# Rescheduling the blocked RNN input product (sums, splits, products) and packing its reload into `xin`

A Trainium2 kernel in raw Bass, reviewed for correctness before it was run.

## The reference

~~~python
import numpy as np
import jax
import jax.numpy as jnp
def _softmax(x, axis=-1):
    return jax.nn.softmax(x, axis=axis)
def _gelu(x):
    return jax.nn.gelu(x, approximate=True)
def _silu(x):
    return jax.nn.silu(x)
def _sigmoid(x):
    return jax.nn.sigmoid(x)
def _layernorm(x, axis=-1, eps=1e-05):
    m = jnp.mean(x, axis=axis, keepdims=True)
    v = jnp.var(x, axis=axis, keepdims=True)
    return (x - m) / jnp.sqrt(v + eps)
def _scatter_add(tgt, idx, src, axis=0):
    return tgt.at[idx].add(src)
def _segment_sum(src, seg, n):
    return jax.ops.segment_sum(src, seg, n)
kernel_name = 'mk_cond_resid_d2_seqx_r2_a05498'
def setup_inputs(seed: int=0):
    np.random.seed(seed)
    _w = jnp.asarray
    def _rec_inputs():
        import jax
        import jax.numpy as jnp
        _rk = jax.random.key(seed)
        x = -0.000125 + 0.9999 * jax.random.normal(jax.random.fold_in(_rk, 1), (32, 128, 512), jnp.float32)
        _lenS = 128 - jax.random.randint(jax.random.fold_in(_rk, 7), (32,), 0, max(1, 128 // 4) + 1, jnp.int32)
        _lenS2 = 128 - jax.random.randint(jax.random.fold_in(_rk, 8), (32,), 0, max(1, 128 // 4) + 1, jnp.int32)
        cond_1024 = -0.00493535 + 1.00056 * jax.random.normal(jax.random.fold_in(_rk, 11), (32, 512), jnp.float32)
        return (x, cond_1024)
    x, cond_1024 = _rec_inputs()
    def _L0_cond_setup():
        import jax, jax.numpy as jnp
        import numpy as np
        N, T, D, H = (64, 256, 512, 512)
        key = jax.random.key(seed)
        k1, k2, k3, k4 = jax.random.split(key, 4)
        x = jax.random.normal(k1, (N, T, D), dtype=jnp.float32)
        h0 = jax.random.normal(k2, (N, H), dtype=jnp.float32)
        Wx = jax.random.normal(k3, (D, H), dtype=jnp.float32) / np.sqrt(D)
        Wh = jax.random.normal(k4, (H, H), dtype=jnp.float32) / np.sqrt(H)
        b = jnp.zeros((H,), dtype=jnp.float32)
        return {'x': x, 'h0': h0, 'Wx': Wx, 'Wh': Wh, 'b': b}
    _L0_cond_all = _L0_cond_setup()
    _L0_cond_in = {k: v for k, v in _L0_cond_all.items() if k in ('Wx', 'Wh', 'b')}
    del _L0_cond_all
    def _L1_cond_setup():
        import jax, jax.numpy as jnp
        import numpy as np
        import math
        N, T, D, H = (64, 256, 512, 512)
        key = jax.random.key(seed)
        k1, k2, k3, k4 = jax.random.split(key, 4)
        x = jax.random.normal(k1, (N, T, D), dtype=jnp.float32)
        h0 = jax.random.normal(k2, (N, H), dtype=jnp.float32)
        Wx = jax.random.normal(k3, (D, 4 * H), dtype=jnp.float32) / math.sqrt(D)
        Wh = jax.random.normal(k4, (H, 4 * H), dtype=jnp.float32) / math.sqrt(H)
        b = jnp.zeros((4 * H,), dtype=jnp.float32)
        return {'x': x, 'h0': h0, 'Wx': Wx, 'Wh': Wh, 'b': b}
    _L1_cond_all = _L1_cond_setup()
    _L1_cond_in = {k: v for k, v in _L1_cond_all.items() if k in ('Wx', 'Wh', 'b')}
    del _L1_cond_all
    return {'x': x, 'cond_1024': cond_1024, 'L0_cond_Wx': _L0_cond_in['Wx'], 'L0_cond_Wh': _L0_cond_in['Wh'], 'L0_cond_b': _L0_cond_in['b'], 'L1_cond_Wx': _L1_cond_in['Wx'], 'L1_cond_Wh': _L1_cond_in['Wh'], 'L1_cond_b': _L1_cond_in['b']}
def reference(x, cond_1024, L0_cond_Wx, L0_cond_Wh, L0_cond_b, L1_cond_Wx, L1_cond_Wh, L1_cond_b):
    import jax
    import jax.numpy as jnp
    def _L0_cond_ref(x, h0, Wx, Wh, b):
        import jax, jax.numpy as jnp
        import numpy as np
        N, T, D, H = (64, 256, 512, 512)
        xW = jnp.einsum('ntd,dh->nth', x, Wx) + b
        xW_t = jnp.swapaxes(xW, 0, 1)
        def step(prev_h, xw):
            next_h = jnp.tanh(prev_h @ Wh + xw)
            return (next_h, next_h)
        _, h_t = jax.lax.scan(step, h0, xW_t)
        return jnp.swapaxes(h_t, 0, 1)
    def _L1_cond_ref(x, h0, Wx, Wh, b):
        import jax, jax.numpy as jnp
        import numpy as np
        import math
        N, T, D, H = (64, 256, 512, 512)
        Hdim = h0.shape[1]
        xW = jnp.einsum('ntd,dg->ntg', x, Wx) + b
        def step(carry, xw_t):
            prev_h, prev_c = carry
            a = xw_t + prev_h @ Wh
            i = jax.nn.sigmoid(a[:, :Hdim])
            f = jax.nn.sigmoid(a[:, Hdim:2 * Hdim])
            o = jax.nn.sigmoid(a[:, 2 * Hdim:3 * Hdim])
            g = jnp.tanh(a[:, 3 * Hdim:])
            next_c = f * prev_c + i * g
            next_h = o * jnp.tanh(next_c)
            return ((next_h, next_c), next_h)
        c0 = jnp.zeros_like(h0)
        _, hs = jax.lax.scan(step, (h0, c0), jnp.swapaxes(xW, 0, 1))
        return jnp.swapaxes(hs, 0, 1)
    x = x + _L0_cond_ref(x, cond_1024, L0_cond_Wx, L0_cond_Wh, L0_cond_b)
    x = x + _L1_cond_ref(x, cond_1024, L1_cond_Wx, L1_cond_Wh, L1_cond_b)
    return x
_drawn_inputs = setup_inputs
def setup_inputs(seed=0):
    import zlib
    import numpy as np
    out = dict(_drawn_inputs(seed))
    spreads = {'L0_cond_b': (0.0, 0.1), 'L1_cond_b': (0.0, 0.295)}
    factors = {}
    for name, (base, spread) in spreads.items():
        noise = np.random.default_rng([zlib.crc32(name.encode()), seed]).standard_normal(out[name].shape)
        drawn = base * np.exp(spread * noise) if base else spread * noise
        out[name] = jnp.asarray(drawn.astype(out[name].dtype))
    for name, factor in factors.items():
        out[name] = (out[name] * factor).astype(out[name].dtype)
    return out
~~~

## The kernel before

This version passed the check below.

Parts that the change does not touch are left out, as marked.

~~~python
from contextlib import ExitStack
import concourse.bass as bass
from concourse import mybir
ALU = mybir.AluOpType
ACT = mybir.ActivationFunctionType
F32 = mybir.dt.float32
F16 = mybir.dt.float16
BF16 = mybir.dt.bfloat16
I32 = mybir.dt.int32
P = 128
TG = 4
DMA = 16
LAG = 7
NX = 8
N0 = 2
S1 = 6
G1 = S1 // TG
S2 = 20
G2 = S2 // TG
S3 = 120
R0 = 14
RG = R0 // TG
RS = R0 + 2
XQ = 6
GX = 2 * XQ
def rnn_lstm_kernel(nc, x, h0, WxR, WhR, bR, WxL, WhL, bL, out):
    B, T, D = x.shape
    H = WhR.shape[0]
    J = H // P
    G = WhL.shape[1] // H
    GH = G * H
    GU = G * P
    NG = T // TG
    assert D == H and B * J == P and TG * B == P and J == TG and GU == 512 and B == 32
    ctx = ExitStack()
    with ctx:
        def sb(name, shape, dt=F32):
            return ctx.enter_context(nc.sbuf_tensor(name, shape, dt))
        def bank(name):
            return ctx.enter_context(nc.psum_tensor(name, [P, 512], F32))
        def sem(name):
            return ctx.enter_context(nc.semaphore(name))
# ... lines 43 to 99 left out
        OF_H, OF_X = 0, 1
        X_PEAK = 7
        R_PEAK = 8 + NG
# ... lines 103 to 113 left out
        HALF = 2 * P
# ... lines 115 to 244 left out
        END = T + LAG
        EXCHANGE_R = 0
        EXCHANGE = {OF_H: 1, OF_X: 2}
        R_SCALE_AT = 1
        R_STEPS_AT = 2
        SCALE_AT = {OF_H: 5, OF_X: 9}
        ROW_SCALE_AT = 8
        BATCHES = [(G1, 3), (4, 4), (8, 4)] + [(g, 2) for g in range(GX, NG, 2)]
        BY_PRODUCT = 3
        BATCH_AT = [SCALE_AT[OF_X], 12] + [TG * g - 6 for g, _ in BATCHES[2:BY_PRODUCT]] + [TG * g - 15 for g, _ in BATCHES[BY_PRODUCT:]]
        PRODUCT_AT, TRANSFER_AT = BATCH_AT[1:BY_PRODUCT], BATCH_AT[BY_PRODUCT:]
        EXCHANGE_BEHIND = {BATCHES[i][0] - 6: i for i in range(BY_PRODUCT, len(BATCHES))}
        TURN_X_AT = {2: 1}
        TURN_X_AT.update({4 * g - 4: g for g in range(3, GX)})
        PEAK_AT = {4 * g - 19: [g] for g in range(8, NG)}
        W_LOW_AT = {6: [(OF_H, 0), (OF_H, 1)], 7: [(OF_H, 2), (OF_H, 3)], 9: [(OF_X, 0)], 10: [(OF_X, 1)], 11: [(OF_X, 3)]}
        W_LOW_LATE_AT = {10: [(OF_X, 2)]}
        R_LOW_AT = {5: OF_X, 13: OF_H}
        PEAK_ON_ACT_AT = {3: [1], 7: [2], 8: [3], 9: [4], 10: [5, 6, 7]}
        W_BOUND_AT = {1: [(OF_H, 0)], 2: [(OF_H, 1)], 3: [(OF_H, 2)], 4: [(OF_H, 3)], 6: [(OF_X, 0)], 7: [(OF_X, 1), (OF_X, 2)], 8: [(OF_X, 3)]}
        W_HIGH_AT = {5: [(OF_H, 0)], 6: [(OF_H, 1), (OF_H, 2)], 7: [(OF_H, 3)], 9: [(OF_X, 1), (OF_X, 2)], 10: [(OF_X, 3)]}
        W_HIGH_LATE_AT = {8: [(OF_X, 0)]}
        R_HIGH_AT = {5: OF_X, 11: OF_H}
        X16_AT = {12: RG}
        X16_AT.update({4 * g - 2: g for g in range(RG + 1, GX)})
        XW_AT = {27: (0, 1), 28: (2,), 29: (3, 4), 30: (5,), 31: (6, 7)}
        XW_HALVES_AT = {32: (0, 1), 33: (2, 3)}
        BIAS_X_AT = 30
        X_ORDER = (1, 5, 6, 2, 7, 3, 4)
        LAST_PRODUCTS = 8
        STEP_0_AT = {2: [0], 3: [1], 4: [2], 5: [3]}
        Y_SCALE_AT = {6: 0, 7: 1}
        Y_HALVES_AT = {11: G1}
        Y_HALVES_AT.update({4 * g + 4: g for g in range(G1 + 1, G2)})
        T_ORDER = (1, 3, 2, 4)
        T_MADE_AT = {14 + i: range(3 * i, min(32, 3 * i + 3)) for i in range(11)}
        T_HIGH_AT = {k: [(T_ORDER[i // 2], i % 2)] for i, k in enumerate((17, 18, 19, 21, 22, 23, 24, 25))}
        T_LOW_AT = T_HIGH_AT
        TURN_FIRST = range(R0, S2 + LAG - 1)
        CONST_AT = 23
        W_STEPS = 5
        X_STEPS = 4
        R_STEPS = 6
# ... lines 288 to 296 left out
        IN_PAIRS = S2 + LAG - 1
        LAST_PAIR = (T - S2) // 2 - 1
# ... lines 299 to 375 left out
        def load_x(eng, g):
            for j, src in enumerate(sliced_dram(x, g * TG)):
                eng.dma_start(xb[g % NX][quarter(j), :, :], src).then_inc(x_in[g % NX], DMA)
        @block.sync
        def _(sp):
# ... lines 381 to 400 left out
            def peaks_to_row(i):
                first, count = BATCHES[i]
                sp.wait_ge(x_peaked, first + count - G1)
                if i == BY_PRODUCT:
                    sp.wait_ge(t_split, 8)
                wait(sp, row_reduced, i - BY_PRODUCT)
                sp.dma_start(peak_row,
                             peaks[:, X_PEAK + first:X_PEAK + first + count]).then_inc(row_loaded, DMA)
            def peaks_to_all(i):
                n = i - BY_PRODUCT
                sp.wait_ge(row_reduced, n + 1)
                wait(sp, scale_step, X_STEPS * (i - 1) + 1 if n > 0 else 0)
                sp.dma_start(peak_wide[:, :], peak_largest.unsqueeze(1).broadcast_to([1, P, 1])).then_inc(wide_loaded, DMA)
            def spread_bias_x():
                sp.wait_ge(t_split, 4)
                sp.dma_start(bias_x, bR.rearrange("(o n) -> o n", o=1).broadcast_to([P, H])).then_inc(bias_x_loaded, DMA)
            def x_inputs(q, half):
                sp.wait_ge(x_out, 2 * (q - XQ) + half + 1)
                sp.wait_ge(xin_zeroed, 1)
                if q > XQ:
                    sp.wait_ge(r_seeded, seeds_of_r(8 * (q - 1) + 4 * half + 3))
                for t in range(TG):
                    for j in range(J):
                        sp.dma_start(xin[quarter(j), 4 * half + t, 0, :],
                                     x_wide[half][quarter(t), j * P:(j + 1) * P]).then_inc(xin_loaded[half], DMA)
            for g in range(NG - 1):
                if g == 3:
                    spread_bias_x()
                if g % 2 == 0 and XQ <= g // 2 + 1 < NG // 2:
                    x_inputs(g // 2 + 1, 1)
                if g % 2 == 1 and XQ <= (g + 3) // 2 < NG // 2:
                    x_inputs((g + 3) // 2, 0)
                if g in EXCHANGE_BEHIND:
                    peaks_to_row(EXCHANGE_BEHIND[g])
                    peaks_to_all(EXCHANGE_BEHIND[g])
                sp.wait_ge(out_done, TG * (g + 1))
                for j, dst in enumerate(sliced_dram(out, g * TG)):
                    sp.dma_start(dst, xb[g % NX][quarter(j), :, :]).then_inc(stored, DMA)
                if g + NX < NG:
                    sp.wait_ge(stored, DMA * J * (g + 1))
                    load_x(sp, g + NX)
            sp.wait_ge(out_done, T - 1)
            for j, dst in enumerate(sliced_dram(out, T - TG)):
                sp.dma_start(dst[:, 0:TG - 1, :], xb[(NG - 1) % NX][quarter(j), 0:TG - 1, :]).then_inc(stored, DMA)
            sp.wait_ge(out_done, T)
            for j in (0, 1):
# ... lines 447 to 450 left out
        def _(pool):
# ... lines 452 to 463 left out
            def add_y(r):
                g, t = group(r)
                if t == 0:
                    x_loaded(pool, g)
                    x_is_turned(pool, g)
                    wait(pool, x_peaked, g + 1 - G1)
                pool.wait_ge(rnn_h, r + 1)
                nc.gpsimd.tensor_tensor(xb[g % NX][:, t, :], xb[g % NX][:, t, :], h_r[r % 2][:, :], ALU.add).then_inc(y_done, 1)
# ... lines 472 to 533 left out
            def wxr_piece(i):
# ... lines 535 to 540 left out
                pool.wait_ge(xw_whole, J)
                wait(pool, xw_made, i - J)
                v = xw.rearrange("p (c k h n) -> p c k h n", c=2, k=2, h=2)
                out, a, b = {1: ((0, 0), (0, 1), (0, 0)), 3: ((0, 1), (1, 0), (0, 1)),
                             2: ((1, 0), (1, 0), (0, 0)), 4: ((1, 1), (1, 1), (1, 0))}[T_ORDER[i - J]]
                nc.gpsimd.tensor_tensor(v[:, out[0], :, out[1], :], v[:, a[0], :, a[1], :], v[:, b[0], :, b[1], :],
                                        ALU.subtract).then_inc(xw_made, 1)
            def bias_x_difference():
                pool.wait_ge(bias_x_loaded, DMA)
                nc.gpsimd.tensor_tensor(bias_x[:, HALF:2 * HALF], bias_x[:, HALF:2 * HALF], bias_x[:, 0:HALF],
                                        ALU.subtract).then_inc(bias_x_done, 1)
            def zeros_beside_xin():
                pool.wait_ge(xw_split, J)
                nc.gpsimd.memset(xin[:, :, :, :], 0.0).then_inc(xin_zeroed, 1)
            def x_sum(q, n):
                top, bottom = x_row(2 * q), x_row(2 * q + 1)
                done = 4 * (q - XQ)
                def block(i):
                    return x_sums[:, (i - 1) * HALF:i * HALF]
                if n == 1:
                    pool.wait_ge(xg_turned, 2 * (q - XQ) + 2)
                    wait(pool, xs_split, 4 * (q - XQ))
                else:
                    pool.wait_ge(xs_summed, done + (1, 3, 2).index(n) if n != 4 else done + 3)
                a, b, op = {1: (bottom[:, 0:HALF], bottom[:, HALF:2 * HALF], ALU.add),
                            3: (top[:, 0:HALF], bottom[:, 0:HALF], ALU.subtract),
                            2: (block(1), top[:, 0:HALF], ALU.subtract),
                            4: (top[:, HALF:2 * HALF], block(2), ALU.subtract)}[n]
                nc.gpsimd.tensor_tensor(block(n), a, b, op).then_inc(xs_summed, 1)
            for k in range(END):
                if k == T:
                    y_in_blocks(T - 2)
                if 0 <= k - LAG < T - 1:
                    add_out(k - LAG)
                if R0 <= k < RS:
                    add_bias_r16(k)
                for i in T_MADE_AT.get(k, []):
                    t_piece(i)
                if k == CONST_AT:
                    constants()
                if S2 <= k - 2 < T - 2 and k % 2 == 0:
                    y_in_blocks(k - 2)
                if k < T:
                    add_yT(k)
                    add_y(k)
                for i in XW_AT.get(k, []):
                    wxr_piece(i)
                if k == BIAS_X_AT:
                    bias_x_difference()
                if k == max(XW_HALVES_AT) + 1:
                    zeros_beside_xin()
                if ahead(k, 12) is not None:
                    x_sum(ahead(k, 12), 1)
                    x_sum(ahead(k, 12), 3)
                if ahead(k, 11) is not None:
                    x_sum(ahead(k, 11), 2)
                    x_sum(ahead(k, 11), 4)
        @block.scalar
        def _(act):
            act.dma_start(h0n[:, :], h0.rearrange("b (j u) -> j b u", j=J)).then_inc(s_h0, DMA)
            act.dma_start(bias_rows_r, bR.rearrange("(j u) -> j u", j=J)).then_inc(s_bias_r, DMA)
            act.dma_start(bias_rows_l.rearrange("j (g u) -> j g u", g=G),
                          bL.rearrange("(g j u) -> j g u", g=G, j=J)).then_inc(s_bias_l, DMA)
            act.wait_ge(ones_done, 1)
            nc.scalar.activation(table_first[:, :], ones[:, 0:1], ACT.Sigmoid)
            act.wait_ge(bias_mm, 1)
# ... lines 607 to 614 left out
            def x16_hi(g):
# ... lines 616 to 619 left out
                nc.scalar.activation(x16[0][g % 2][:, :, :], xT[g % 2][:, :, :, :].rearrange("p k t b -> p k (t b)"), ACT.Copy,
                                     scale=g_scale_r[:, OF_X, g:g + 1]).then_inc(x16_high, 1)
            def y_scale(g):
                first, end = N0 if g == 0 else 0, min(TG, S1 - TG * g)
# ... lines 624 to 637 left out
            def y_pair_hi(s):
# ... lines 639 to 642 left out
                act.wait_ge(t_split, 4)
                wait(act, pair_mm, (s - S2) // 2 - 3)
                nc.scalar.activation(y_pair(yS[0][g % 2], t), y_pair_f32(g, t), ACT.Copy,
                                     scale=g_scale[:, OF_X, g:g + 1]).then_inc(y_high, 1)
# ... lines 647 to 712 left out
            def other_half_out(r):
                g, t = group(r)
                act.wait_ge(rnn_mm, r + 1)
                wait(act, rnn_pre, r - 1 - R0)
                nc.scalar.activation(xr[r % 2][0:64, :], ps_r[r % 2][64:128, P:2 * P], ACT.Copy, scale=unscale_r[64:128, g:g + 1])
                nc.scalar.activation(xr[r % 2][64:128, :], ps_r[r % 2][0:64, P:2 * P], ACT.Copy,
# ... lines 719 to 725 left out
                g, t = group(r)
                act.wait_ge(rnn_pre, r - 1 - R0)
                group_scales(act, g)
                if r == RS:
                    act.wait_ge(bias_r_zeros, 1)
                nc.scalar.activation(ps_r[r % 2][:, 0:2 * P], bias_r_0[:, :], ACT.Copy,
                                     scale=g_inverses[:, 3, g:g + 1]).then_inc(r_seeded, 1)
            def seed_xin(r):
                act.wait_ge(rnn_pre, r - 1 - R0)
                act.wait_ge(xin_loaded[r % 8 // TG], DMA * J * TG * (r // 8 - XQ + 1))
                nc.scalar.activation(ps_r[r % 2][:, 0:2 * P], xin[:, r % 8, :, :].rearrange("p z u -> p (z u)"),
                                     ACT.Copy).then_inc(r_seeded, 1)
            def wxr_high(k):
                act.wait_ge(xw_made, 4)
                act.wait_ge(t_split, 8)
                chunk = slice(k * H, (k + 1) * H)
                nc.scalar.activation(tx[0][:, chunk], xw[:, chunk], ACT.Copy).then_inc(xw_high, 1)
            def x_rows_high(q):
                act.wait_ge(xg_turned, 2 * (q - XQ) + 2)
                group_scales(act, 2 * q)
                if q == XQ:
                    input_product_done(act, S2 - 1)
                    act.wait_ge(y_split, G2 - G1)
                else:
                    x_products_done(act, q - 1, 4)
                scale = g_scale_r[:, OF_X, 2 * q:2 * q + 1]
                nc.scalar.activation(xs_top[0], x_row(2 * q), ACT.Copy, scale=scale).then_inc(xs_high, 1)
                nc.scalar.activation(xs_22[0], x_row(2 * q + 1)[:, HALF:2 * HALF], ACT.Copy, scale=scale).then_inc(xs_high, 1)
            def x_sums_high(q, i):
                act.wait_ge(xs_summed, 4 * (q - XQ + 1))
                cols = slice(i * 2 * HALF, (i + 1) * 2 * HALF)
                nc.scalar.activation(xs_sums[0][:, cols], x_sums[:, cols], ACT.Copy,
                                     scale=g_scale_r[:, OF_X, 2 * q:2 * q + 1]).then_inc(xs_high, 1)
            def seed_xa(q):
                act.wait_ge(bias_x_done, 1)
                if q == XQ:
                    act.wait_ge(x_bank_written, 1)
                nc.scalar.activation(ps_x[0][:, 0:HALF], bias_x[:, 0:HALF], ACT.Copy,
                                     scale=g_inverses[:, 3, 2 * q:2 * q + 1]).then_inc(xa_seeded, 1)
# ... lines 765 to 767 left out
            def copy_xm1(q):
                x_products_done(act, q, 1)
                nc.scalar.activation(ps_x[0][:, HALF:2 * HALF], ps_x[0][:, 0:HALF], ACT.Copy).then_inc(xm1_copied, 1)
            def take_xm5(q):
                x_products_done(act, q, 5)
                wait(act, xd_sum, q - XQ)
                nc.scalar.activation(xm5_wide, ps_x[1][:, HALF:2 * HALF], ACT.Copy).then_inc(xm5_out, 1)
            def copy_xu2(q):
                x_products_done(act, q, 6)
                nc.scalar.activation(ps_x[1][:, 0:HALF], ps_x[0][:, HALF:2 * HALF], ACT.Copy).then_inc(xu2_copied, 1)
            def take_x(q, half):
                x_products_done(act, q, 4 if half else 3)
                wait(act, xin_loaded[half], DMA * J * TG * (q - XQ))
                nc.scalar.activation(x_wide[half], ps_x[half][:, :], ACT.Copy).then_inc(x_out, 1)
            def rnn_h_hi(r):
                g = (r + 1) // TG
                act.wait_ge(rnn_hT, r + 2)
                act.wait_ge(rnn_mm, r + 1)
                group_scales(act, g)
                nc.scalar.activation(hT_r_hi[:, :, :], hT_r[:, :, :], ACT.Copy, scale=g_scale_r[:, OF_H, g:g + 1]).then_inc(rnn_hi, 1)
            def seed_l(s):
                g, _ = group(s)
# ... lines 790 to 797 left out
            def gates_from_psum(s):
                act.wait_ge(lstm_mm, s + 1)
                wait(act, lstm_h, s)
                sums = ps_l[s % 4]
                nc.scalar.activation(gates[:, 0:2 * P], sums[:, 0:2 * P], ACT.Sigmoid, scale=unscale_l(s)).then_inc(lstm_act, 1)
# ... lines 803 to 815 left out
            def rnn_tanh(r):
                if r < R0:
                    act.wait_ge(rnn_mm, r + 1)
                else:
                    act.wait_ge(rnn_pre, r + 1 - R0)
                wait(act, y_done, r - 1)
                nc.scalar.activation(h_r[r % 2][:, :], ps_r[r % 2][:, 0:P] if r < R0 else pre_r[:, :], ACT.Tanh).then_inc(rnn_h, 1)
            for k in range(END):
# ... lines 824 to 886 left out
                if RS <= k + 2 < 8 * XQ:
                    seed_r(k + 2)
                if 8 * XQ <= k + 2 < T:
                    seed_xin(k + 2)
                if R0 - 1 <= k < T - 1:
                    rnn_h_hi(k)
                for i in XW_HALVES_AT.get(k, []):
                    wxr_high(i)
                if ahead(k, 10) is not None:
                    x_rows_high(ahead(k, 10))
                    seed_xa(ahead(k, 10))
                if ahead(k, 9) is not None:
                    copy_xm1(ahead(k, 9))
                    x_sums_high(ahead(k, 9), 0)
                    seed_xd(ahead(k, 9))
                if ahead(k, 8) is not None:
                    take_xm5(ahead(k, 8))
                    x_sums_high(ahead(k, 8), 1)
                if ahead(k, 7) is not None:
                    copy_xu2(ahead(k, 7))
                if ahead(k, 4) is not None:
                    take_x(ahead(k, 4), 0)
                if ahead(k, 3) is not None:
                    take_x(ahead(k, 3), 1)
                if k in Y_SCALE_AT:
# ... lines 912 to 929 left out
        def _(dve):
# ... lines 931 to 938 left out
            def turn_x(g):
# ... lines 940 to 946 left out
                nc.vector.transpose(xT[g % 2][:, :, :, :].rearrange("p k t b -> p t k b"),
                                    xb[g % NX][:, :, :].rearrange("p t (l k) -> p t k l", k=J)).then_inc(x_turned, 1)
            def turn_block(g):
                x_loaded(dve, g)
                if g - GX >= 5:
                    dve.wait_ge(yT_done, TG * (g - 4))
                elif g - GX >= 3:
                    dve.wait_ge(yT_done, TG * (g - 4))
                    dve.wait_ge(x16_split, g - 5 + 1 - RG)
                nc.vector.transpose(x_T(g).rearrange("p k t b -> p t k b"),
                                    xb[g % NX][:, :, :].rearrange("p t (l k) -> p t k l", k=J)).then_inc(xg_turned, 1)
            def wxr_low(k):
                dve.wait_ge(xw_high, k + 1)
                chunk = slice(k * H, (k + 1) * H)
                nc.vector.tensor_tensor(tx[1][:, chunk], xw[:, chunk], tx[0][:, chunk], ALU.subtract).then_inc(xw_split, 1)
            def x_rows_low(q):
                dve.wait_ge(xs_high, 4 * (q - XQ) + 2)
                scale = g_scale_r[:, OF_X, 2 * q:2 * q + 1]
                nc.vector.scalar_tensor_tensor(out=xs_top[1], in0=x_row(2 * q), scalar=scale, in1=xs_top[0],
                                               op0=ALU.mult, op1=ALU.subtract).then_inc(xs_split, 1)
                nc.vector.scalar_tensor_tensor(out=xs_22[1], in0=x_row(2 * q + 1)[:, HALF:2 * HALF], scalar=scale, in1=xs_22[0],
                                               op0=ALU.mult, op1=ALU.subtract).then_inc(xs_split, 1)
            def x_sums_low(q, i):
                dve.wait_ge(xs_high, 4 * (q - XQ) + 3 + i)
                cols = slice(i * 2 * HALF, (i + 1) * 2 * HALF)
                nc.vector.scalar_tensor_tensor(out=xs_sums[1][:, cols], in0=x_sums[:, cols],
                                               scalar=g_scale_r[:, OF_X, 2 * q:2 * q + 1], in1=xs_sums[0][:, cols],
                                               op0=ALU.mult, op1=ALU.subtract).then_inc(xs_split, 1)
            def add_xm5(q):
                dve.wait_ge(xm5_out, q - XQ + 1)
                dve.wait_ge(xu2_copied, q - XQ + 1)
                x_products_done(dve, q, 2)
                nc.vector.tensor_tensor(ps_x[0][:, HALF:2 * HALF], ps_x[0][:, HALF:2 * HALF], xm5_wide, ALU.add).then_inc(xb_sum, 1)
            def add_xu3(q):
                x_products_done(dve, q, 7)
                nc.vector.tensor_tensor(ps_x[1][:, HALF:2 * HALF], ps_x[1][:, 0:HALF], xm5_wide, ALU.add).then_inc(xd_sum, 1)
            def x16_lo(g):
                dve.wait_ge(x16_high, g - RG + 1)
                nc.vector.scalar_tensor_tensor(out=x16[1][g % 2][:, :, :],
                                               in0=xT[g % 2][:, :, :, :].rearrange("p k t b -> p k (t b)"),
                                               scalar=g_scale_r[:, OF_X, g:g + 1], in1=x16[0][g % 2][:, :, :],
                                               op0=ALU.mult, op1=ALU.subtract).then_inc(x16_split, 1)
            def peak_of_x(g):
                x_loaded(dve, g)
                if g == 8:
                    dve.wait_ge(x_peaked, g - G1)
                nc.vector.tensor_reduce(peaks[:, X_PEAK + g:X_PEAK + g + 1], xb[g % NX][:, :, :].rearrange("p t u -> p (t u)"),
                                        mybir.AxisListType.X, ALU.max, apply_absolute_value=True).then_inc(x_peaked, 1)
            def y_pair_lo(s):
                g, t = group(s)
                dve.wait_ge(y_high, y_splits(s))
                nc.vector.scalar_tensor_tensor(out=y_pair(yS[1][g % 2], t), in0=y_pair_f32(g, t), scalar=g_scale[:, OF_X, g:g + 1],
                                               in1=y_pair(yS[0][g % 2], t), op0=ALU.mult, op1=ALU.subtract).then_inc(y_split, 1)
            def y_lo(g):
                dve.wait_ge(y_high, g - G1 + 1)
                nc.vector.scalar_tensor_tensor(out=in_halves(y16[1][g % 2], g), in0=in_f32(g),
                                               scalar=g_scale[:, OF_X, g:g + 1], in1=in_halves(y16[0][g % 2], g),
                                               op0=ALU.mult, op1=ALU.subtract).then_inc(y_split, 1)
            def spread(exchange, n):
                dve.wait_ge(peaks_T, exchange + 1)
                nc.vector.tensor_reduce(peak_col[0:n, :], ps_pk[0:n, 0:P], mybir.AxisListType.X, ALU.max).then_inc(peaks_col, 1)
                dve.wait_ge(peaks_col, exchange + 1)
                if exchange == 0:
                    dve.wait_ge(ident_done, 1)
                nc.vector.tensor_scalar(peak_diag[0:n, 0:n], ident[0:n, 0:n], peak_col[0:n, :], None, ALU.mult).then_inc(peaks_diag, 1)
            def unit_and_products(first, inverse_h, inverse_x, scale, least, done, steps):
                unit = factors[:, first:first + 1]
                nc.vector.tensor_scalar(unit, inverse_h, inverse_x, least, ALU.max, ALU.mult).then_inc(done, 1)
                dve.wait_ge(done, steps + 1)
                nc.vector.tensor_scalar(factors[:, first + 1:first + 3], scale[:, :], unit, None, ALU.mult).then_inc(done, 1)
            def weight_scale(of):
                col, done = slice(of, of + 1), w_step[of]
# ... lines 1019 to 1134 left out
            def hidden(s):
# ... lines 1136 to 1159 left out
                else:
                    dve.wait_ge(lstm_h, n)
                    wait(dve, lstm_hT_lo, m - 1)
                    nc.vector.scalar_tensor_tensor(out=h_lo[:, :], in0=h_l[s % 2][:, :], scalar=factor, in1=h_hi[:, :],
                                                   op0=ALU.mult, op1=ALU.subtract).then_inc(lstm_lo, 1)
                    dve.wait_ge(lstm_lo, m)
                    nc.vector.transpose(hT_lo[:, :, :], by_chunk(h_lo[:, :])).then_inc(lstm_hT_lo, 1)
            def rnn_add_r16(r):
# ... lines 1168 to 1172 left out
                nc.vector.scalar_tensor_tensor(out=pre_r[:, :], in0=ps_r[r % 2][:, 0:P], scalar=unscale_r[:, g:g + 1],
                                               in1=xr[r % 2][:, :], op0=ALU.mult, op1=ALU.add).then_inc(rnn_pre, 1)
            def rnn_h_lo(r):
                g, n = (r + 1) // TG, r + 2 - R0
                dve.wait_ge(rnn_hi, n)
                nc.vector.scalar_tensor_tensor(out=hT_r_lo[:, :, :].rearrange("p k b -> p (k b)"),
                                               in0=hT_r[:, :, :].rearrange("p k b -> p (k b)"),
                                               scalar=g_scale_r[:, OF_H, g:g + 1],
                                               in1=hT_r_hi[:, :, :].rearrange("p k b -> p (k b)"),
                                               op0=ALU.mult, op1=ALU.subtract).then_inc(rnn_lo, 1)
            def rnn_turn(r):
                dve.wait_ge(rnn_h, r + 1)
                wait(dve, yT_done, r)
                nc.vector.transpose(hT_r[:, :, :], by_chunk(h_r[r % 2][:, :])).then_inc(rnn_hT, 1)
            turn_x(0)
            start_state()
            rnn_weight_peak()
            for k in range(END):
# ... lines 1191 to 1194 left out
                        spread(EXCHANGE_R, 2)
                    if k == R_SCALE_AT + 1:
                        rnn_weight_peaks()
                    if k == SCALE_AT[OF_H]:
                        spread(EXCHANGE[OF_H], J)
                        weight_scale(OF_H)
                    if k in TURN_X_AT:
                        turn_x(TURN_X_AT[k])
                if 0 <= k - LAG:
                    cell(k - LAG)
                    if k == LAG:
                        turn_x(2)
                    if R0 <= k < T:
                        rnn_h_lo(k - 1)
                    hidden(k - LAG)
                if k in PRODUCT_AT:
                    spread(exchange_x(BATCH_AT.index(k)), BATCHES[BATCH_AT.index(k)][1])
                if k - 1 in TRANSFER_AT:
                    reduce_row(BATCH_AT.index(k - 1))
                if k == SCALE_AT[OF_X]:
                    spread(EXCHANGE[OF_X], J + BATCHES[0][1])
                for of, chunk in W_LOW_AT.get(k, []):
# ... lines 1217 to 1234 left out
                    y_pair_lo(k - 3)
                if k in X16_AT:
                    x16_lo(X16_AT[k])
                if k == ROW_SCALE_AT:
                    weight_scale(OF_X)
                if LAG <= k < T and k not in TURN_FIRST:
                    rnn_turn(k)
                if k < T and pair_at(k - 1) is not None:
                    add_u3(pair_at(k - 1))
                if ahead(k, 13) is not None:
                    turn_block(2 * ahead(k, 13))
                if ahead(k, 12) is not None:
                    turn_block(2 * ahead(k, 12) + 1)
                for i in XW_HALVES_AT.get(k, []):
                    wxr_low(i)
                if ahead(k, 10) is not None:
                    x_rows_low(ahead(k, 10))
                if ahead(k, 9) is not None:
                    x_sums_low(ahead(k, 9), 0)
                if ahead(k, 8) is not None:
                    x_sums_low(ahead(k, 8), 1)
                if ahead(k, 6) is not None:
                    add_xm5(ahead(k, 6))
                if ahead(k, 5) is not None:
                    add_xu3(ahead(k, 5))
                if k == T:
                    y_pair_lo(T - 2)
                if k == T + 1:
                    add_m5(LAST_PAIR - 1)
                    add_u3(LAST_PAIR - 1)
                if k == T + 3:
                    add_m5(LAST_PAIR)
                    add_u3(LAST_PAIR)
                for of, chunk in W_LOW_LATE_AT.get(k, []):
# ... lines 1269 to 1287 left out
        def _(pe):
# ... lines 1289 to 1395 left out
            ALL = [(0, 0, 0), (0, 0, 1), (0, 1, 0), (0, 1, 1), (1, 0, 0), (1, 0, 1)]
# ... lines 1397 to 1431 left out
            def product_r(r):
# ... lines 1433 to 1435 left out
                if t == 0:
                    pe.wait_ge(x_turned, g + 1)
                wait(pe, r_seeded, r - 1)
                for k in range(J):
                    for j in range(J):
                        last = nc.tensor.matmul(ps_r[r % 2][quarter(j), 0:P], xT[g % 2][:, k, t, :],
                                                wr_raw[OF_X][:, k * H + j * P:k * H + (j + 1) * P], start=False, stop=False,
                                                skip_group_check=True)
                last.then_inc(x_mm, 1)
            def recurrent_r(r):
                if r == 0:
                    pe.wait_ge(s_wr[OF_H], DMA)
                pe.wait_ge(rnn_hT, r + 1)
                for k in range(J):
                    for j in range(J):
                        last = nc.tensor.matmul(ps_r[r % 2][quarter(j), 0:P], hT_r[:, k, :],
                                                wr_raw[OF_H][:, k * H + j * P:k * H + (j + 1) * P], start=False, stop=(k == J - 1),
                                                skip_group_check=True)
                last.then_inc(rnn_mm, 1)
            def quadrant_of_r16(w, chunk, c):
                return w[:, chunk * H:(chunk + 1) * H].rearrange("p (m c u) -> p c m u", m=2, c=2)[:, c, :, :]
            def x_block(q, n):
                done = 4 * (q - XQ)
                if n == 1:
                    pe.wait_ge(xs_split, done + 2)
                    pe.wait_ge(xa_seeded, q - XQ + 1)
                elif n == 5:
                    if q == XQ:
                        pe.wait_ge(xw_split, J)
                    pe.wait_ge(xs_split, done + 3)
                    pe.wait_ge(xd_seeded, q - XQ + 1)
                elif n == 6:
                    pe.wait_ge(xm1_copied, q - XQ + 1)
                elif n in (2, 7):
                    pe.wait_ge(xs_split, done + 4)
                    pe.wait_ge(xm5_out, q - XQ + 1)
                    pe.wait_ge(xu2_copied, q - XQ + 1)
                elif n == 3:
                    pe.wait_ge(xb_sum, q - XQ + 1)
                else:
                    pe.wait_ge(xd_sum, q - XQ + 1)
                out = {1: (0, 0), 2: (0, 0), 6: (0, 1), 3: (0, 1), 5: (1, 1), 7: (1, 0), 4: (1, 0)}[n]
                to = ps_x[out[0]][:, out[1] * HALF:(out[1] + 1) * HALF]
                x_home, x_at = {1: (xs_top, 0), 2: (xs_top, HALF), 4: (xs_22, 0), 5: (xs_sums, 0), 6: (xs_sums, HALF),
                                7: (xs_sums, 2 * HALF), 3: (xs_sums, 3 * HALF)}[n]
                w_home, w_row, w_at = {1: (wr[OF_X], 0, 0), 2: (wr[OF_X], 2, HALF), 3: (wr[OF_X], 2, 0), 5: (tx, 0, 0),
                                       7: (tx, 0, HALF), 6: (tx, 2, 0), 4: (tx, 2, HALF)}[n]
                for x_part, w_part in ((0, 0), (0, 1), (1, 0)):
                    for k in (0, 1):
                        first = (w_row + k) * H + w_at
                        last = nc.tensor.matmul(to, x_home[x_part][:, x_at + k * P:x_at + (k + 1) * P],
                                                w_home[w_part][:, first:first + HALF], start=False,
                                                stop=(x_part == 1 and k == 1), skip_group_check=True)
                last.then_inc(xp_mm, 1)
            def recurrent_r16(r):
                if r == R0:
                    pe.wait_ge(r_split, 6)
                if r >= 8 * XQ:
                    pe.wait_ge(r_seeded, seeds_of_r(r))
                pe.wait_ge(rnn_hi, r + 1 - R0)
                for h_part, w_part in ((0, 0), (0, 1), (1, 0)):
                    if h_part == 1:
                        pe.wait_ge(rnn_lo, r + 1 - R0)
                    for k in (0, 1):
                        for p in (0, 1):
                            for c in (0, 1):
                                last = nc.tensor.matmul(ps_r[r % 2][quarter(2 * p + c), 0:2 * P],
                                                        (hT_r_hi, hT_r_lo)[h_part][:, 2 * p + k, :],
                                                        quadrant_of_r16(wr[OF_H][w_part], 2 * p + k, c), start=False,
                                                        stop=(h_part == 1 and k == 1), skip_group_check=(r >= RS))
                last.then_inc(rnn_mm, 1)
            def product_r16(r):
                g, t = group(r)
# ... lines 1509 to 1516 left out
                for x_part, w_part in ((0, 0), (0, 1), (1, 0)):
                    for k in (0, 1):
                        for p in (0, 1):
                            for c in (0, 1):
                                last = nc.tensor.matmul(ps_r[r % 2][quarter(2 * p + c), 0:2 * P],
# ... lines 1522 to 1524 left out
                                                        skip_group_check=(r >= RS))
                last.then_inc(x_mm, 1)
            def turn_peaks(exchange, cols):
                nc.tensor.matmul(ps_pk[0:cols.stop - cols.start, 0:P], peaks[:, cols], ident[:, :], start=True,
                                 stop=True).then_inc(peaks_T, 1)
            def spread_peaks(exchange, n):
                if exchange == 0:
                    pe.wait_ge(ones_done, 1)
                pe.wait_ge(peaks_diag, exchange + 1)
                nc.tensor.matmul(ps_pk[:, P:P + n], ones[0:n, :], peak_diag[0:n, 0:n], start=True, stop=True).then_inc(peaks_all, 1)
            def next_product_r(r):
                if r < R0:
# ... lines 1537 to 1665 left out
_INS = ["x", "cond_1024", "L0_cond_Wx", "L0_cond_Wh", "L0_cond_b", "L1_cond_Wx", "L1_cond_Wh", "L1_cond_b"]
def kernel(**inputs):
# ... lines 1668 to 1672 left out
    for name in _INS:
        a = np.ascontiguousarray(inputs[name])
        arrays[f"in_{name}"] = a
        args.append(nc.dram_tensor(f"in_{name}", a.shape, mybir.dt.from_np(a.dtype), kind="ExternalInput").ap())
    shape = inputs["x"].shape
    out = nc.dram_tensor("out_0", shape, F32, kind="ExternalOutput").ap()
# ... lines 1679 to 1682 left out
~~~

## The change

The change spreads the seven-product computation of the RNN input more evenly over the eight steps of a block, so that Vector, GpSimd and Scalar work falls on less busy steps. The top row and the first two sums are split before the second row block and the last two sums, with tighter waits on the earlier products. Each matmul of a product is issued as four 32-row matmuls, one per step of the group. The reload into `xin` uses half as many DMAs, placing both output halves beside each other on partitions 0 to 63.

~~~diff
--- before.py
+++ after.py
@@ -419,11 +419,12 @@
                 sp.wait_ge(xin_zeroed, 1)
                 if q > XQ:
                     sp.wait_ge(r_seeded, seeds_of_r(8 * (q - 1) + 4 * half + 3))
                 for t in range(TG):
-                    for j in range(J):
-                        sp.dma_start(xin[quarter(j), 4 * half + t, 0, :],
-                                     x_wide[half][quarter(t), j * P:(j + 1) * P]).then_inc(xin_loaded[half], DMA)
+                    for c in (0, 1):
+                        sp.dma_start(xin[quarter(c), 4 * half + t, :, :],
+                                     x_wide[half][quarter(t), :].rearrange("b (m c u) -> b c m u", m=2, c=2)[:, c, :, :]
+                                     ).then_inc(xin_loaded[half], DMA)
             for g in range(NG - 1):
                 if g == 3:
                     spread_bias_x()
                 if g % 2 == 0 and XQ <= g // 2 + 1 < NG // 2:
@@ -559,10 +560,10 @@
                     return x_sums[:, (i - 1) * HALF:i * HALF]
                 if n == 1:
                     pool.wait_ge(xg_turned, 2 * (q - XQ) + 2)
                     wait(pool, xs_split, 4 * (q - XQ))
-                else:
-                    pool.wait_ge(xs_summed, done + (1, 3, 2).index(n) if n != 4 else done + 3)
+                elif n in (2, 4):
+                    pool.wait_ge(xs_summed, done + n - 1)
                 a, b, op = {1: (bottom[:, 0:HALF], bottom[:, HALF:2 * HALF], ALU.add),
                             3: (top[:, 0:HALF], bottom[:, 0:HALF], ALU.subtract),
                             2: (block(1), top[:, 0:HALF], ALU.subtract),
                             4: (top[:, HALF:2 * HALF], block(2), ALU.subtract)}[n]
@@ -579,8 +580,14 @@
                 if k == CONST_AT:
                     constants()
                 if S2 <= k - 2 < T - 2 and k % 2 == 0:
                     y_in_blocks(k - 2)
+                if ahead(k, 11) is not None:
+                    x_sum(ahead(k, 11), 1)
+                    x_sum(ahead(k, 11), 2)
+                if ahead(k, 9) is not None:
+                    x_sum(ahead(k, 9), 3)
+                    x_sum(ahead(k, 9), 4)
                 if k < T:
                     add_yT(k)
                     add_y(k)
                 for i in XW_AT.get(k, []):
@@ -588,14 +595,8 @@
                 if k == BIAS_X_AT:
                     bias_x_difference()
                 if k == max(XW_HALVES_AT) + 1:
                     zeros_beside_xin()
-                if ahead(k, 12) is not None:
-                    x_sum(ahead(k, 12), 1)
-                    x_sum(ahead(k, 12), 3)
-                if ahead(k, 11) is not None:
-                    x_sum(ahead(k, 11), 2)
-                    x_sum(ahead(k, 11), 4)
         @block.scalar
         def _(act):
             act.dma_start(h0n[:, :], h0.rearrange("b (j u) -> j b u", j=J)).then_inc(s_h0, DMA)
             act.dma_start(bias_rows_r, bR.rearrange("(j u) -> j u", j=J)).then_inc(s_bias_r, DMA)
@@ -731,29 +732,33 @@
                 nc.scalar.activation(ps_r[r % 2][:, 0:2 * P], bias_r_0[:, :], ACT.Copy,
                                      scale=g_inverses[:, 3, g:g + 1]).then_inc(r_seeded, 1)
             def seed_xin(r):
                 act.wait_ge(rnn_pre, r - 1 - R0)
-                act.wait_ge(xin_loaded[r % 8 // TG], DMA * J * TG * (r // 8 - XQ + 1))
+                act.wait_ge(xin_loaded[r % 8 // TG], DMA * 2 * TG * (r // 8 - XQ + 1))
                 nc.scalar.activation(ps_r[r % 2][:, 0:2 * P], xin[:, r % 8, :, :].rearrange("p z u -> p (z u)"),
                                      ACT.Copy).then_inc(r_seeded, 1)
             def wxr_high(k):
                 act.wait_ge(xw_made, 4)
                 act.wait_ge(t_split, 8)
                 chunk = slice(k * H, (k + 1) * H)
                 nc.scalar.activation(tx[0][:, chunk], xw[:, chunk], ACT.Copy).then_inc(xw_high, 1)
-            def x_rows_high(q):
+            def x_top_high(q):
                 act.wait_ge(xg_turned, 2 * (q - XQ) + 2)
                 group_scales(act, 2 * q)
                 if q == XQ:
                     input_product_done(act, S2 - 1)
                     act.wait_ge(y_split, G2 - G1)
                 else:
+                    x_products_done(act, q - 1, 2)
+                nc.scalar.activation(xs_top[0], x_row(2 * q), ACT.Copy,
+                                     scale=g_scale_r[:, OF_X, 2 * q:2 * q + 1]).then_inc(xs_high, 1)
+            def x_22_high(q):
+                if q > XQ:
                     x_products_done(act, q - 1, 4)
-                scale = g_scale_r[:, OF_X, 2 * q:2 * q + 1]
-                nc.scalar.activation(xs_top[0], x_row(2 * q), ACT.Copy, scale=scale).then_inc(xs_high, 1)
-                nc.scalar.activation(xs_22[0], x_row(2 * q + 1)[:, HALF:2 * HALF], ACT.Copy, scale=scale).then_inc(xs_high, 1)
+                nc.scalar.activation(xs_22[0], x_row(2 * q + 1)[:, HALF:2 * HALF], ACT.Copy,
+                                     scale=g_scale_r[:, OF_X, 2 * q:2 * q + 1]).then_inc(xs_high, 1)
             def x_sums_high(q, i):
-                act.wait_ge(xs_summed, 4 * (q - XQ + 1))
+                act.wait_ge(xs_summed, 4 * (q - XQ) + 2 + 2 * i)
                 cols = slice(i * 2 * HALF, (i + 1) * 2 * HALF)
                 nc.scalar.activation(xs_sums[0][:, cols], x_sums[:, cols], ACT.Copy,
                                      scale=g_scale_r[:, OF_X, 2 * q:2 * q + 1]).then_inc(xs_high, 1)
             def seed_xa(q):
@@ -776,9 +781,9 @@
                 x_products_done(act, q, 6)
                 nc.scalar.activation(ps_x[1][:, 0:HALF], ps_x[0][:, HALF:2 * HALF], ACT.Copy).then_inc(xu2_copied, 1)
             def take_x(q, half):
                 x_products_done(act, q, 4 if half else 3)
-                wait(act, xin_loaded[half], DMA * J * TG * (q - XQ))
+                wait(act, xin_loaded[half], DMA * 2 * TG * (q - XQ))
                 nc.scalar.activation(x_wide[half], ps_x[half][:, :], ACT.Copy).then_inc(x_out, 1)
             def rnn_h_hi(r):
                 g = (r + 1) // TG
                 act.wait_ge(rnn_hT, r + 2)
@@ -892,14 +897,15 @@
                     rnn_h_hi(k)
                 for i in XW_HALVES_AT.get(k, []):
                     wxr_high(i)
                 if ahead(k, 10) is not None:
-                    x_rows_high(ahead(k, 10))
+                    x_top_high(ahead(k, 10))
+                    x_sums_high(ahead(k, 10), 0)
                     seed_xa(ahead(k, 10))
                 if ahead(k, 9) is not None:
                     copy_xm1(ahead(k, 9))
-                    x_sums_high(ahead(k, 9), 0)
                     seed_xd(ahead(k, 9))
+                    x_22_high(ahead(k, 9))
                 if ahead(k, 8) is not None:
                     take_xm5(ahead(k, 8))
                     x_sums_high(ahead(k, 8), 1)
                 if ahead(k, 7) is not None:
@@ -958,17 +964,19 @@
             def wxr_low(k):
                 dve.wait_ge(xw_high, k + 1)
                 chunk = slice(k * H, (k + 1) * H)
                 nc.vector.tensor_tensor(tx[1][:, chunk], xw[:, chunk], tx[0][:, chunk], ALU.subtract).then_inc(xw_split, 1)
-            def x_rows_low(q):
-                dve.wait_ge(xs_high, 4 * (q - XQ) + 2)
-                scale = g_scale_r[:, OF_X, 2 * q:2 * q + 1]
-                nc.vector.scalar_tensor_tensor(out=xs_top[1], in0=x_row(2 * q), scalar=scale, in1=xs_top[0],
-                                               op0=ALU.mult, op1=ALU.subtract).then_inc(xs_split, 1)
-                nc.vector.scalar_tensor_tensor(out=xs_22[1], in0=x_row(2 * q + 1)[:, HALF:2 * HALF], scalar=scale, in1=xs_22[0],
+            def x_top_low(q):
+                dve.wait_ge(xs_high, 4 * (q - XQ) + 1)
+                nc.vector.scalar_tensor_tensor(out=xs_top[1], in0=x_row(2 * q), scalar=g_scale_r[:, OF_X, 2 * q:2 * q + 1],
+                                               in1=xs_top[0], op0=ALU.mult, op1=ALU.subtract).then_inc(xs_split, 1)
+            def x_22_low(q):
+                dve.wait_ge(xs_high, 4 * (q - XQ) + 3)
+                nc.vector.scalar_tensor_tensor(out=xs_22[1], in0=x_row(2 * q + 1)[:, HALF:2 * HALF],
+                                               scalar=g_scale_r[:, OF_X, 2 * q:2 * q + 1], in1=xs_22[0],
                                                op0=ALU.mult, op1=ALU.subtract).then_inc(xs_split, 1)
             def x_sums_low(q, i):
-                dve.wait_ge(xs_high, 4 * (q - XQ) + 3 + i)
+                dve.wait_ge(xs_high, 4 * (q - XQ) + 2 + 2 * i)
                 cols = slice(i * 2 * HALF, (i + 1) * 2 * HALF)
                 nc.vector.scalar_tensor_tensor(out=xs_sums[1][:, cols], in0=x_sums[:, cols],
                                                scalar=g_scale_r[:, OF_X, 2 * q:2 * q + 1], in1=xs_sums[0][:, cols],
                                                op0=ALU.mult, op1=ALU.subtract).then_inc(xs_split, 1)
@@ -1200,12 +1208,14 @@
                         weight_scale(OF_H)
                     if k in TURN_X_AT:
                         turn_x(TURN_X_AT[k])
                 if 0 <= k - LAG:
+                    if 8 * XQ - 14 <= k < T:
+                        rnn_h_lo(k - 1)
                     cell(k - LAG)
                     if k == LAG:
                         turn_x(2)
-                    if R0 <= k < T:
+                    if R0 <= k < 8 * XQ - 14:
                         rnn_h_lo(k - 1)
                     hidden(k - LAG)
                 if k in PRODUCT_AT:
                     spread(exchange_x(BATCH_AT.index(k)), BATCHES[BATCH_AT.index(k)][1])
@@ -1240,24 +1250,24 @@
                 if LAG <= k < T and k not in TURN_FIRST:
                     rnn_turn(k)
                 if k < T and pair_at(k - 1) is not None:
                     add_u3(pair_at(k - 1))
-                if ahead(k, 13) is not None:
-                    turn_block(2 * ahead(k, 13))
+                if ahead(k, 14) is not None:
+                    turn_block(2 * ahead(k, 14))
                 if ahead(k, 12) is not None:
                     turn_block(2 * ahead(k, 12) + 1)
                 for i in XW_HALVES_AT.get(k, []):
                     wxr_low(i)
                 if ahead(k, 10) is not None:
-                    x_rows_low(ahead(k, 10))
-                if ahead(k, 9) is not None:
-                    x_sums_low(ahead(k, 9), 0)
+                    x_top_low(ahead(k, 10))
+                    x_sums_low(ahead(k, 10), 0)
                 if ahead(k, 8) is not None:
+                    x_22_low(ahead(k, 8))
                     x_sums_low(ahead(k, 8), 1)
                 if ahead(k, 6) is not None:
                     add_xm5(ahead(k, 6))
-                if ahead(k, 5) is not None:
-                    add_xu3(ahead(k, 5))
+                if ahead(k, 4) is not None:
+                    add_xu3(ahead(k, 4))
                 if k == T:
                     y_pair_lo(T - 2)
                 if k == T + 1:
                     add_m5(LAST_PAIR - 1)
@@ -1456,14 +1466,14 @@
                 return w[:, chunk * H:(chunk + 1) * H].rearrange("p (m c u) -> p c m u", m=2, c=2)[:, c, :, :]
             def x_block(q, n):
                 done = 4 * (q - XQ)
                 if n == 1:
-                    pe.wait_ge(xs_split, done + 2)
+                    pe.wait_ge(xs_split, done + 1)
                     pe.wait_ge(xa_seeded, q - XQ + 1)
                 elif n == 5:
                     if q == XQ:
                         pe.wait_ge(xw_split, J)
-                    pe.wait_ge(xs_split, done + 3)
+                    pe.wait_ge(xs_split, done + 2)
                     pe.wait_ge(xd_seeded, q - XQ + 1)
                 elif n == 6:
                     pe.wait_ge(xm1_copied, q - XQ + 1)
                 elif n in (2, 7):
@@ -1474,19 +1484,21 @@
                     pe.wait_ge(xb_sum, q - XQ + 1)
                 else:
                     pe.wait_ge(xd_sum, q - XQ + 1)
                 out = {1: (0, 0), 2: (0, 0), 6: (0, 1), 3: (0, 1), 5: (1, 1), 7: (1, 0), 4: (1, 0)}[n]
-                to = ps_x[out[0]][:, out[1] * HALF:(out[1] + 1) * HALF]
+                cols = slice(out[1] * HALF, (out[1] + 1) * HALF)
                 x_home, x_at = {1: (xs_top, 0), 2: (xs_top, HALF), 4: (xs_22, 0), 5: (xs_sums, 0), 6: (xs_sums, HALF),
                                 7: (xs_sums, 2 * HALF), 3: (xs_sums, 3 * HALF)}[n]
                 w_home, w_row, w_at = {1: (wr[OF_X], 0, 0), 2: (wr[OF_X], 2, HALF), 3: (wr[OF_X], 2, 0), 5: (tx, 0, 0),
                                        7: (tx, 0, HALF), 6: (tx, 2, 0), 4: (tx, 2, HALF)}[n]
                 for x_part, w_part in ((0, 0), (0, 1), (1, 0)):
                     for k in (0, 1):
                         first = (w_row + k) * H + w_at
-                        last = nc.tensor.matmul(to, x_home[x_part][:, x_at + k * P:x_at + (k + 1) * P],
-                                                w_home[w_part][:, first:first + HALF], start=False,
-                                                stop=(x_part == 1 and k == 1), skip_group_check=True)
+                        for t in range(TG):
+                            at = x_at + k * P + t * B
+                            last = nc.tensor.matmul(ps_x[out[0]][quarter(t), cols], x_home[x_part][:, at:at + B],
+                                                    w_home[w_part][:, first:first + HALF], start=False,
+                                                    stop=(x_part == 1 and k == 1), skip_group_check=True)
                 last.then_inc(xp_mm, 1)
             def recurrent_r16(r):
                 if r == R0:
                     pe.wait_ge(r_split, 6)
~~~

## The check

The check is the build for the chip, then a run in the instruction-level simulator with its race detector on. The run must end, and the outputs must be finite and agree with the reference within bounds. The ways it can end:

A. it passes
B. a data race: two accesses to the same memory (SBUF, PSUM or DRAM) that nothing orders, a PSUM bank conflict among them
C. a semaphore race: a wait that different increments can meet, or an increment or clear that is not ordered with a wait and can change what the wait sees
D. deadlock or hang: instructions wait on each other for ever, whether the build finds the cycle, the simulator stops, or the run times out
E. NaN or inf turns up in an output or on the way
F. wrong values: finite, but they differ from the reference by more than the check allows
G. a read of memory that was never written or still holds another tile's data, or an access out of bounds
H. the build refuses the kernel: no space, an operand or instruction that the hardware rules do not allow, or a check of the builder such as low-precision accumulation
I. the chip stops the program with an error

## The review, before the run

**`xin` layout.** The new DMA puts chunk 2m+c at `xin[quarter(c), 4 * half + t, m, :]`. `seed_xin` copies both halves into `ps_r[:, 0:2P]`. `other_half_out` moves `ps_r[0:64, P:2P]` into `xr[64:128]`, and `rnn_add_r16` adds `xr` to the unscaled `ps_r[:, 0:P]`. Chunks 0 and 1 therefore arrive through m=0, and chunks 2 and 3 through m=1 on quarters 2 and 3. Quarters 2 and 3 of `xin` stay zero from the `memset`, which SP awaits through `xin_zeroed`. Both sides of the DMA are [32, 2, 128].

**`xin_loaded`.** There are 2·TG = 8 DMAs per half and block. `seed_xin` waits for `DMA * 2 * TG * (r // 8 - XQ + 1)` and `take_x` for `DMA * 2 * TG * (q - XQ)`. Both match. Reuse of `xin` is still held by `r_seeded`, which now covers both halves of each row.

**`xs_summed`.** The order is now 1, 2, 3, 4.
- Sum 2 waits done+1 for block 1, and sum 4 waits done+3, which covers block 2.
- Sum 3 has no wait of its own. Its inputs and the old contents of its block were covered by the waits of sum 1, earlier on the same engine.
- `x_sums_high` waits done+2 for blocks 1 and 2, and done+4 for blocks 3 and 4.

**`xs_high` and `xs_split`.** Both engines run top, sums 0, 22, sums 1.
- The Vector waits are +1, +2, +3, +4.
- Products 1 and 5 need +1 and +2, product 6 follows 5, and products 2 and 7 wait +4, which also covers `xs_22` for product 4.
- The next block's sum 1 waits for all four splits.

**Reuse of the split buffers.** With `X_ORDER = (1, 5, 6, 2, 7, 3, 4)`, product 2 is the last reader of `xs_top` and comes after 5 and 6, the readers of sums 1 and 2. `x_products_done(act, q - 1, 2)` is therefore enough for top and sums 0. `x_22_high` waits for product 4, and sums 1 follows it on Scalar. The first-block waits on the older buffers sit in `x_top_high`, ahead of the rest.

**`x_T` buffers.** `turn_block(2q)` moves to k=8q-14 and keeps its wait for `yT_done` 8q-16, which step 8q-17 supplies. `peak_of_x(2q)` at 8q-19 already needed that group loaded. Pool's later reads at 8q-9 precede `add_yT` of the same group on Pool, so a later overwrite is ordered.

**Products.** Row t·32+b of the old output is column `x_at + k * P + t * B + b` of the stationary operand, so each quarter receives the same sum. All quarters and columns are still covered. Scalar seeds do not change the written bits (the Trainium skill, PSUM page), so the existing `x_bank_written` step serves as before. The one increment on the last matmul follows `recurrent_r16`; the skill's TensorE page says matmuls complete in program order.

**PSUM banks.** `add_xu3` works on `ps_x[1]` after product 7, while product 3 writes `ps_x[0]`. Product 4 waits for `xd_sum`. No two engines meet in a bank.

**`rnn_h_lo`.** The ranges 14 to 33 and 34 to 127 cover each k once. It waits for `rnn_h_hi(k-1)`, from the previous Scalar iteration, which awaits `rnn_mm` ≥ k. `hT_r_lo` is thus free and `hT_r` is visible.

**Progress.** Pool at 8q-11 needs `turn_block(2q+1)` at 8q-12, which needs `add_yT(8q-13)`. Scalar at 8q-10 needs Pool at 8q-11. Each leads to earlier work.

**Least trust.** `add_xu3` now runs at 8q-4, and the tensor loop that places product 4 is left out. `take_x(q, 1)` consumes product 4 at 8q-3. If product 4 sits at 8q-4 ahead of matmuls Vector needs in that iteration, the engines would lock. The consumers of the other products suggest it sits at 8q-3 or late in 8q-4, and both placements are safe. Memory sharing of `x_T(12)`, written one step sooner, is also unseen.

A 86%, B 4%, C 1%, D 4%, E 1%, F 2%, G 1%, H 1%, I 0%

Forecast: A

## The result

The version passed the check.

## An earlier try

An earlier version of this change failed with a data race:

~~~text
RaceCondition: Single-core race (core 0)
READ(g_inverses) without proper synchronization with prior op WRITE(g_inverses) which is DVE instruction #465, but this READ is only synchronized with DVE instructions through #463.
Prior Instruction I-7434 : DVE Reciprocal wait:S[scale_step]>=15 out=[dt.float32@g_inverses_set+12:[[192, 128], [32, 6], [1, 2]]] in=[dt.float32@g_products_set+12:[[192, 128], [32, 6], [1, 2]]]  update:S[scale_step]++1
Current Instruction I-3226 : ACT Activation wait:S[first_bank_of_x_blocks_written]>=1 out=[dt.float32@ps_pk_set:[[512, 128], [1, 256]]] in=[dt.float32@wxl_raw1_set+1536:[[2048, 128], [1, 256]], 0, dt.float32@g_inverses_set+108:[[192, 128], [1, 1]], 0] func=ActivationFunctionType.Copy  update:S[first_x_quarter_seeded]++1
Prior Instruction Traceback:
  File 
~~~

From that version to this one:

~~~diff
--- before.py
+++ after.py
@@ -891,23 +891,22 @@
                     seed_a(pair_at(k + 1))
                 if RS <= k + 2 < 8 * XQ:
                     seed_r(k + 2)
                 if 8 * XQ <= k + 2 < T:
                     seed_xin(k + 2)
                 if R0 - 1 <= k < T - 1:
                     rnn_h_hi(k)
                 for i in XW_HALVES_AT.get(k, []):
                     wxr_high(i)
-                if ahead(k, 11) is not None:
-                    seed_xa(ahead(k, 11))
                 if ahead(k, 10) is not None:
                     x_top_high(ahead(k, 10))
                     x_sums_high(ahead(k, 10), 0)
+                    seed_xa(ahead(k, 10))
                 if ahead(k, 9) is not None:
                     copy_xm1(ahead(k, 9))
                     seed_xd(ahead(k, 9))
                     x_22_high(ahead(k, 9))
                 if ahead(k, 8) is not None:
                     take_xm5(ahead(k, 8))
                     x_sums_high(ahead(k, 8), 1)
                 if ahead(k, 7) is not None:
                     copy_xu2(ahead(k, 7))
~~~

## Which parts matter

Each of these was run through the same check:

- the change without its part at lines 1460 to 1488 (from `pe.wait_ge(xs_split, done + 2)`) of the kernel before: deadlocked ("DeadlockException: Deadlock detected! / simulate(): machine quiescent with 7 timeline(s) still parked — deadlock: /   core 0 I-1131: parked on SemWait { wait: SyncWait { sync_type: semaphore, id: 174, ant_name: Some("rnn_h_turned"), wait_mode: sem_ge_imm, wait_value: Some(42), wait_reg: None }, receive_overhead_ns: 35 }")

## Why

**Scale factors read by `seed_xa`.** `seed_xa` reads `g_inverses[:, 3, 2 * q:2 * q + 1]` and has no wait of its own on the scales. Its printed waits are `bias_x_done` and, for the first block, `x_bank_written`. In the passing version it follows `x_top_high(ahead(k, 10))` in the same trip, and that function calls `group_scales(act, 2 * q)`. The body of `group_scales` is left out.

The earlier try shows what this order does. There `seed_xa(ahead(k, 11))` ran ahead of `x_top_high`. The race report names Vector's reciprocal writing `g_inverses` from offset 12 in pairs of columns, which is groups 12 and 13. The Scalar read is at offset 108 = 3·32 + 12, which is group 12, the first block. Scalar was synchronised with Vector only through #463, and the write is #465. In the diff between the two versions, only the place of `seed_xa` moves.

**Split counts on PE.** Vector now raises `xs_split` in the order top, sums 0, `xs_22`, sums 1. Product 1 reads `xs_top` and needs +1. Product 5 reads columns 0 to HALF of `xs_sums` and needs +2. The new waits say so.

The run without the part at line 1460 keeps the old `done + 3` for product 5 and deadlocks. The third increment is now `x_22_low`, in Vector's `ahead(k, 8)` branch. For q = 6 this is trip 40, if `ahead(k, n)` means k = 8q − n, as the review reads it.

In that trip `rnn_turn(k)` stands before `x_22_low`. The reported wait is `rnn_h_turned` at 42. `rnn_h_hi(40)` is one printed call that waits for that count, r + 2 = 42, and `rnn_turn(40)` is the call that would raise it.

The likely cycle has four links:
- PE stands at product 5, waiting for the third split.
- Vector reaches `x_22_low` only after `rnn_turn(40)`.
- That turn needs `rnn_tanh(40)`, which needs `rnn_add_r16(40)`.
- That addition needs `recurrent_r16(40)`, which PE issues after product 5.

The last link rests on the PE loop, which is left out. The message names neither the engine nor PE's wait. With `done + 2` the count comes from `x_sums_low(q, 0)`, two trips earlier.

The omitted part also holds the four-row-block matmuls, so the run does not separate them from the waits. Old waits with new matmuls: not run.

**Reuse of the split buffers.** `X_ORDER` is 1, 5, 6, 2, 7, 3, 4. Product 2 is the last reader of `xs_top` and comes after 5 and 6, the readers of sums 1 and 2. Hence `x_products_done(act, q - 1, 2)` covers top and sums 0. `xs_22` is read by product 4, and `x_22_high` waits for that one. Sums 1 follows `x_22_high` on Scalar, so it is covered too. In trip 8q − 11 `take_x(q - 1, 1)` has already made Scalar wait for product 4 of the previous block, so these waits restate an order which that earlier trip gives.

**Sums on Pool.** Sum 2 waits `done + 1` and sum 4 waits `done + 3`. `x_sums_high` waits for +2 and +4. Keeping the old full count in the first of these would make Scalar's trip 8q−10 wait for Pool's trip 8q−9 (not run).

**`xin`.** Each block and half issues 4·2 = 8 DMAs, and both Scalar waits use `DMA * 2 * TG`. Quarters 2 and 3 stay zero from the memset. With the old count of 16 per block, `seed_xin` would wait for increments that never come (not run).

**Products by quarter.** Column `t * B + b` of the stationary operand now goes to row b of `quarter(t)`, the row it reached before. The one increment sits on the last matmul.

**Not settled.** The runs do not show whether moving `add_xu3` or splitting `rnn_h_lo` is needed, nor where PE places each product.

## On a chip

The simulator pass does not show timing, nor what PSUM holds when a chip run starts. Every product is issued with `start=False`, and the Trainium skill's PSUM page says the written bits persist from the previous kernel, so the result on a chip leans on the code behind `x_bank_written`, which is left out. Nothing shown is a chip run.

## The review in hindsight

The forecast was right. One step that a run bears on was matching the new Vector order to the waits: "Products 1 and 5 need +1 and +2". The run without that part, which also dropped the quarter matmuls, agrees that it matters, though the review treated it as data ordering only and did not say that the old `done + 3` would now stop progress.

There is one real gap. The review never checked what orders `seed_xa`'s read of `g_inverses`. That function has no wait on `scale_step` among its printed waits, so in the code printed what protects it is its place behind `x_top_high`, which calls `group_scales(act, 2 * q)`. The earlier try failed exactly there.

The review gave its least trust to `add_xu3` and the placement of product 4. The run passed with both as they stand, so they did not lock the engines; no run shows where PE places product 4.

## What to carry to other kernels

When work moves between trips, list for each moved call the waits it borrows from calls ahead of it on the same engine; here `seed_xa`, moved one branch earlier, lost the ordering that `group_scales` gave it, and raced. When the order of increments on a shared counter changes, recompute every wait against the new order. A wait that is too high is not merely slow: when the later increment stands behind work that depends on the waiter, it can deadlock.
